# Second-layer top-4 expert choice rewritten with match_replace on padded score tiles, with tail and row-list steps reordered on the vector engine

A Trainium2 kernel in raw Bass, reviewed for correctness before it was run.

## The reference

~~~python
import numpy as np
import jax
import jax.numpy as jnp
def _softmax(x, axis=-1):
    return jax.nn.softmax(x, axis=axis)
def _gelu(x):
    return jax.nn.gelu(x, approximate=True)
def _silu(x):
    return jax.nn.silu(x)
def _sigmoid(x):
    return jax.nn.sigmoid(x)
def _layernorm(x, axis=-1, eps=1e-05):
    m = jnp.mean(x, axis=axis, keepdims=True)
    v = jnp.var(x, axis=axis, keepdims=True)
    return (x - m) / jnp.sqrt(v + eps)
def _scatter_add(tgt, idx, src, axis=0):
    return tgt.at[idx].add(src)
def _segment_sum(src, seg, n):
    return jax.ops.segment_sum(src, seg, n)
kernel_name = 'mk_seq_postln_d2_jaxref_r8_7d7fcf'
def setup_inputs(seed: int=0):
    np.random.seed(seed)
    _w = jnp.asarray
    def _L0_attn_setup():
        import jax, jax.numpy as jnp
        import numpy as np
        D_MODEL = 128
        NHEAD = 16
        HEAD_DIM = D_MODEL // NHEAD
        MAX_POS = 256
        def _rope_tables(seq_len, dim):
            inv_freq = 1.0 / 10000.0 ** (jnp.arange(0, dim, 2, dtype=jnp.float32) / dim)
            t = jnp.arange(seq_len, dtype=jnp.float32)[:, None]
            freqs = t * inv_freq[None, :]
            emb = jnp.concatenate([freqs, freqs], axis=-1)
            return (jnp.cos(emb), jnp.sin(emb))
        def _rotate_half(x):
            x1, x2 = jnp.split(x, 2, axis=-1)
            return jnp.concatenate([-x2, x1], axis=-1)
        def _apply_rope(x, cos, sin):
            c = cos[None, :, None, :]
            s = sin[None, :, None, :]
            return x * c + _rotate_half(x) * s
        key = jax.random.key(seed)
        ks = jax.random.split(key, 9)
        B, L, D = (4, 256, D_MODEL)
        lim = 1.0 / np.sqrt(D)
        def lin(k):
            kw, kb = jax.random.split(k)
            W = jax.random.uniform(kw, (D, D), jnp.float32, -lim, lim)
            b = jax.random.uniform(kb, (D,), jnp.float32, -lim, lim)
            return (W, b)
        Wq, bq = lin(ks[0])
        Wk, bk = lin(ks[1])
        Wv, bv = lin(ks[2])
        Wo, bo = lin(ks[3])
        x = jax.random.normal(ks[4], (B, L, D), jnp.float32)
        return {'x': x, 'Wq': Wq, 'bq': bq, 'Wk': Wk, 'bk': bk, 'Wv': Wv, 'bv': bv, 'Wo': Wo, 'bo': bo}
    _L0_attn_in = _L0_attn_setup()
    def _L0_ffn_setup():
        import jax, jax.numpy as jnp
        import numpy as np
        CAPACITY_FACTOR = 1.0
        key = jax.random.key(seed)
        ks = jax.random.split(key, 5)
        B, S, D, E, F = (2, 256, 128, 8, 512)
        x = jax.random.normal(ks[0], (B, S, D), dtype=jnp.float32)
        Ws = jax.random.normal(ks[1], (D, E), dtype=jnp.float32) * (1.0 / np.sqrt(D))
        bs = jnp.zeros((E,), dtype=jnp.float32)
        W1 = jax.random.normal(ks[2], (E, D, F), dtype=jnp.float32) * (1.0 / np.sqrt(D))
        b1 = jnp.zeros((E, F), dtype=jnp.float32)
        W2 = jax.random.normal(ks[3], (E, F, D), dtype=jnp.float32) * (1.0 / np.sqrt(F))
        b2 = jnp.zeros((E, D), dtype=jnp.float32)
        return {'x': x, 'Ws': Ws, 'bs': bs, 'W1': W1, 'b1': b1, 'W2': W2, 'b2': b2}
    _L0_ffn_in = _L0_ffn_setup()
    def _L1_attn_setup():
        import jax, jax.numpy as jnp
        import numpy as np
        DIM = 128
        HEADS = 16
        DIM_HEAD = DIM // HEADS
        LATENT = DIM // 4
        SCALE = DIM_HEAD ** (-0.5)
        key = jax.random.key(seed)
        ks = jax.random.split(key, 8)
        B, S = (2, 256)
        init = lambda k, shape, fan_in: jax.random.normal(k, shape, jnp.float32) * fan_in ** (-0.5)
        return {'x': jax.random.normal(ks[0], (B, S, DIM), jnp.float32), 'Wq': init(ks[1], (DIM, DIM), DIM), 'bq': jnp.zeros((DIM,), jnp.float32), 'Wl': init(ks[2], (DIM, LATENT), DIM), 'bl': jnp.zeros((LATENT,), jnp.float32), 'Wk': init(ks[3], (LATENT, DIM), LATENT), 'bk': jnp.zeros((DIM,), jnp.float32), 'Wv': init(ks[4], (LATENT, DIM), LATENT), 'bv': jnp.zeros((DIM,), jnp.float32), 'Wo': init(ks[5], (DIM, DIM), DIM), 'bo': jnp.zeros((DIM,), jnp.float32)}
    _L1_attn_in = _L1_attn_setup()
    def _L1_ffn_setup():
        import jax, jax.numpy as jnp
        import numpy as np
        B, L, D = (4, 64, 128)
        E, TOP_K = (16, 4)
        F = 4 * D
        key = jax.random.key(seed)
        ks = jax.random.split(key, 6)
        scale = 0.02
        return {'x': jax.random.normal(ks[0], (B, L, D), jnp.float32), 'keys': jax.random.normal(ks[1], (E, D), jnp.float32), 'w1': jax.random.normal(ks[2], (E, F, D), jnp.float32) * scale, 'b1': jnp.zeros((E, F), jnp.float32), 'w2': jax.random.normal(ks[3], (E, D, F), jnp.float32) * scale, 'b2': jnp.zeros((E, D), jnp.float32), 'rw': jax.random.normal(ks[4], (E, D), jnp.float32) * scale, 'rb': jnp.zeros((E,), jnp.float32)}
    _L1_ffn_in = _L1_ffn_setup()
    _d = {'L0_attn_x': _L0_attn_in['x'], 'L0_attn_Wq': _L0_attn_in['Wq'], 'L0_attn_bq': _L0_attn_in['bq'], 'L0_attn_Wk': _L0_attn_in['Wk'], 'L0_attn_bk': _L0_attn_in['bk'], 'L0_attn_Wv': _L0_attn_in['Wv'], 'L0_attn_bv': _L0_attn_in['bv'], 'L0_attn_Wo': _L0_attn_in['Wo'], 'L0_attn_bo': _L0_attn_in['bo'], 'L0_ffn_Ws': _L0_ffn_in['Ws'], 'L0_ffn_bs': _L0_ffn_in['bs'], 'L0_ffn_W1': _L0_ffn_in['W1'], 'L0_ffn_b1': _L0_ffn_in['b1'], 'L0_ffn_W2': _L0_ffn_in['W2'], 'L0_ffn_b2': _L0_ffn_in['b2'], 'L1_attn_Wq': _L1_attn_in['Wq'], 'L1_attn_bq': _L1_attn_in['bq'], 'L1_attn_Wl': _L1_attn_in['Wl'], 'L1_attn_bl': _L1_attn_in['bl'], 'L1_attn_Wk': _L1_attn_in['Wk'], 'L1_attn_bk': _L1_attn_in['bk'], 'L1_attn_Wv': _L1_attn_in['Wv'], 'L1_attn_bv': _L1_attn_in['bv'], 'L1_attn_Wo': _L1_attn_in['Wo'], 'L1_attn_bo': _L1_attn_in['bo'], 'L1_ffn_keys': _L1_ffn_in['keys'], 'L1_ffn_w1': _L1_ffn_in['w1'], 'L1_ffn_b1': _L1_ffn_in['b1'], 'L1_ffn_w2': _L1_ffn_in['w2'], 'L1_ffn_b2': _L1_ffn_in['b2'], 'L1_ffn_rw': _L1_ffn_in['rw'], 'L1_ffn_rb': _L1_ffn_in['rb']}
    _x0 = _d['L0_attn_x']
    _d['L0_attn_x'] = jax.random.normal(jax.random.fold_in(jax.random.key(seed), 1), (8, 256, 128), dtype=_x0.dtype)
    del _x0
    return _d
def reference(L0_attn_x, L0_attn_Wq, L0_attn_bq, L0_attn_Wk, L0_attn_bk, L0_attn_Wv, L0_attn_bv, L0_attn_Wo, L0_attn_bo, L0_ffn_Ws, L0_ffn_bs, L0_ffn_W1, L0_ffn_b1, L0_ffn_W2, L0_ffn_b2, L1_attn_Wq, L1_attn_bq, L1_attn_Wl, L1_attn_bl, L1_attn_Wk, L1_attn_bk, L1_attn_Wv, L1_attn_bv, L1_attn_Wo, L1_attn_bo, L1_ffn_keys, L1_ffn_w1, L1_ffn_b1, L1_ffn_w2, L1_ffn_b2, L1_ffn_rw, L1_ffn_rb):
    def _L0_attn_ref(x, Wq, bq, Wk, bk, Wv, bv, Wo, bo):
        import jax, jax.numpy as jnp
        import numpy as np
        D_MODEL = 128
        NHEAD = 16
        HEAD_DIM = D_MODEL // NHEAD
        MAX_POS = 256
        def _rope_tables(seq_len, dim):
            inv_freq = 1.0 / 10000.0 ** (jnp.arange(0, dim, 2, dtype=jnp.float32) / dim)
            t = jnp.arange(seq_len, dtype=jnp.float32)[:, None]
            freqs = t * inv_freq[None, :]
            emb = jnp.concatenate([freqs, freqs], axis=-1)
            return (jnp.cos(emb), jnp.sin(emb))
        def _rotate_half(x):
            x1, x2 = jnp.split(x, 2, axis=-1)
            return jnp.concatenate([-x2, x1], axis=-1)
        def _apply_rope(x, cos, sin):
            c = cos[None, :, None, :]
            s = sin[None, :, None, :]
            return x * c + _rotate_half(x) * s
        B, L, D = x.shape
        H, hd = (NHEAD, HEAD_DIM)
        q = (x @ Wq.T + bq).reshape(B, L, H, hd)
        k = (x @ Wk.T + bk).reshape(B, L, H, hd)
        v = (x @ Wv.T + bv).reshape(B, L, H, hd)
        cos, sin = _rope_tables(L, hd)
        q = _apply_rope(q, cos, sin)
        k = _apply_rope(k, cos, sin)
        scores = jnp.einsum('bqhd,bkhd->bhqk', q, k) / np.sqrt(hd).astype(np.float32)
        attn = jax.nn.softmax(scores, axis=-1)
        out = jnp.einsum('bhqk,bkhd->bqhd', attn, v).reshape(B, L, D)
        return out @ Wo.T + bo
    def _L0_ffn_ref(x, Ws, bs, W1, b1, W2, b2):
        import jax, jax.numpy as jnp
        import numpy as np
        CAPACITY_FACTOR = 1.0
        B, S, D = x.shape
        E = Ws.shape[1]
        N = B * S
        k = int(CAPACITY_FACTOR * N / E)
        xf = x.reshape(N, D)
        route_prob = jax.nn.softmax(xf @ Ws + bs, axis=-1).T
        route_vals, routes = jax.lax.top_k(route_prob, k)
        xin = xf[routes]
        h = jax.nn.gelu(jnp.einsum('ekd,edf->ekf', xin, W1) + b1[:, None, :])
        out = jnp.einsum('ekf,efd->ekd', h, W2) + b2[:, None, :]
        out = out * route_vals[..., None]
        final = jnp.zeros((N, D), dtype=x.dtype).at[routes.reshape(-1)].add(out.reshape(-1, D))
        return final.reshape(B, S, D)
    def _L1_attn_ref(x, Wq, bq, Wl, bl, Wk, bk, Wv, bv, Wo, bo):
        import jax, jax.numpy as jnp
        import numpy as np
        DIM = 128
        HEADS = 16
        DIM_HEAD = DIM // HEADS
        LATENT = DIM // 4
        SCALE = DIM_HEAD ** (-0.5)
        B, S, D = x.shape
        H, Dh = (HEADS, DIM_HEAD)
        q = (x @ Wq + bq).reshape(B, S, H, Dh)
        latent = x @ Wl + bl
        k = (latent @ Wk + bk).reshape(B, S, H, Dh)
        v = (latent @ Wv + bv).reshape(B, S, H, Dh)
        scores = jnp.einsum('bihd,bjhd->bhij', q, k) * SCALE
        attn = jax.nn.softmax(scores, axis=-1)
        out = jnp.einsum('bhij,bjhd->bihd', attn, v).reshape(B, S, D)
        out = out @ Wo + bo
        return out
    def _L1_ffn_ref(x, keys, w1, b1, w2, b2, rw, rb):
        import jax, jax.numpy as jnp
        import numpy as np
        B, L, D = (4, 64, 128)
        E, TOP_K = (16, 4)
        F = 4 * D
        diff = x[:, :, None, :] - keys
        dist2 = jnp.sum(diff * diff, axis=-1)
        logits = -dist2 + jnp.einsum('bld,ed->ble', x, rw) + rb
        topv, topi = jax.lax.top_k(logits, TOP_K)
        w = jax.nn.softmax(topv, axis=-1)
        hidden = jax.nn.gelu(jnp.einsum('bld,efd->blef', x, w1) + b1, approximate=False)
        exp_out = jnp.einsum('blef,edf->bled', hidden, w2) + b2
        sel = jnp.take_along_axis(exp_out, topi[..., None], axis=2)
        fused = jnp.sum(w[..., None] * sel, axis=2)
        return fused
    x = L0_attn_x
    x = _layernorm(x + _L0_attn_ref(x, L0_attn_Wq, L0_attn_bq, L0_attn_Wk, L0_attn_bk, L0_attn_Wv, L0_attn_bv, L0_attn_Wo, L0_attn_bo), axis=-1)
    x = _layernorm(x + _L0_ffn_ref(x, L0_ffn_Ws, L0_ffn_bs, L0_ffn_W1, L0_ffn_b1, L0_ffn_W2, L0_ffn_b2), axis=-1)
    x = _layernorm(x + _L1_attn_ref(x, L1_attn_Wq, L1_attn_bq, L1_attn_Wl, L1_attn_bl, L1_attn_Wk, L1_attn_bk, L1_attn_Wv, L1_attn_bv, L1_attn_Wo, L1_attn_bo), axis=-1)
    x = _layernorm(x + _L1_ffn_ref(x, L1_ffn_keys, L1_ffn_w1, L1_ffn_b1, L1_ffn_w2, L1_ffn_b2, L1_ffn_rw, L1_ffn_rb), axis=-1)
    return x
_drawn_inputs = setup_inputs
def setup_inputs(seed=0):
    import zlib
    import numpy as np
    out = dict(_drawn_inputs(seed))
    spreads = {'L0_ffn_bs': (0.0, 0.1),
     'L0_ffn_b1': (0.0, 0.294),
     'L0_ffn_b2': (0.0, 0.1),
     'L1_attn_bq': (0.0, 0.411),
     'L1_attn_bl': (0.0, 0.1),
     'L1_attn_bk': (0.0, 2.0),
     'L1_attn_bv': (0.0, 0.1),
     'L1_attn_bo': (0.0, 0.1),
     'L1_ffn_b1': (0.0, 0.347),
     'L1_ffn_b2': (0.0, 0.1),
     'L1_ffn_rb': (0.0, 2.0)}
    factors = {'L0_attn_Wq': 2.75,
     'L0_attn_bq': 8.0,
     'L0_attn_Wk': 2.672,
     'L0_attn_bk': 8.0,
     'L1_ffn_rw': 8.0}
    for name, (base, spread) in spreads.items():
        noise = np.random.default_rng([zlib.crc32(name.encode()), seed]).standard_normal(out[name].shape)
        drawn = base * np.exp(spread * noise) if base else spread * noise
        out[name] = jnp.asarray(drawn.astype(out[name].dtype))
    for name, factor in factors.items():
        out[name] = (out[name] * factor).astype(out[name].dtype)
    return out
~~~

## The kernel before

This version passed the check below.

Parts that the change does not touch are left out, as marked.

~~~python
from contextlib import ExitStack
import numpy as np
import concourse.bass as bass
from concourse import mybir
F32 = mybir.dt.float32
F16 = mybir.dt.float16
BF16 = mybir.dt.bfloat16
I32 = mybir.dt.int32
ALU = mybir.AluOpType
ACT = mybir.ActivationFunctionType
AX = mybir.AxisListType
P = 128
TOK = 2048
NT = TOK // P
L = 256
NB = TOK // L
H = 16
HD = 8
HP = 32
NJ = H // 4
NROW = 3 * HD
MUNIT = 64.0
SCALE = float(np.float32(1.0) / np.sqrt(np.float32(HD)))
EPS = 1e-5
E0, E1 = 8, 16
F = 512
NF = F // P
CAP = TOK // E0
TOPK = 4
LAT = 32
CH = 512
NROWS = [E0 * NT, E1 * NT]
KT = [n // P for n in NROWS]
NJT = [E0 * CAP // P, TOK * TOPK // P]
NPAIR = NJT[1] + E1 - 1
RING, XRING = 32, 8
NIB = 6
NWORD = (NPAIR + NIB - 1) // NIB
NPK = NWORD * NIB
ROWS = TOK
XW = [P + E0 + 1, P + 2 * E1]
EARLY = 12
TURN = [(0, 4), (4, 8), (8, 12), (12, 14), (14, 16)]
WB, W2AT = F, F + NF
WROW = W2AT + F
FIRST, LAST = -6, 4
NBITS = 30
# ... lines 48 to 58 left out
TURNS = {p: [t for t in range(NJT[1]) if turn_step(t) == p] for p in range(-1, NPAIR + 4)}
LISTS = {p: [t for t in range(NJT[1]) if list_step(t) == p] for p in range(-1, NPAIR + 4)}
def program(nc, d):
    ctx = ExitStack()
    with ctx:
        def sb(name, shape, dt=F32):
            return ctx.enter_context(nc.sbuf_tensor(name, shape, dt))
        def sem(name):
            return ctx.enter_context(nc.semaphore(name))
# ... lines 68 to 82 left out
        XB = sb("XB", [P, NT, P])
# ... lines 84 to 96 left out
        X = sb("X", [P, NT, P])
        XT = sb("XT", [P, TOK])
        Y = sb("Y", [P, NT, P])
# ... lines 100 to 115 left out
        QT = [queries[:, 512 * i:512 * i + 512].bitcast(F16).rearrange("p (j l) -> p j l", j=NJ) for i in range(2)]
# ... lines 117 to 122 left out
        OT = queries[:, 1024:2048].rearrange("p (a b l) -> p a b l", a=2, b=2)
        rden = sb("rden", [P, 2, 16])
        on = sb("on", [P, 2, H, HD])
        oxT = sb("oxT", [P, L])
        lg = sb("lg", [P, NT, E1])
        pr = sb("pr", [P, NT, E1])
        pr0 = pr[:, :, :].rearrange("p t e -> p (t e)")[:, 0:P]
        prob_of = [pr0.rearrange("p (t e) -> p t e", e=E0), pr[:, :, :]]
        gate = sb("gate", [P, NT, 2 * E1])
        dest = gate[:, :, E1:2 * E1]
        row_base = sb("row_base", [P, NT])
        gtm = sb("gtm", [P, NT, E1])
        eqm = sb("eqm", [P, NT, E1])
        eqb = sb("eqb", [P, NT, E0], BF16)
        cum = [sb(f"cum{i}", [P, NT, E1 // 2 + E1]) for i in range(2)]
        cmp_ = sb("cmp", [P, NT, E1])
        score = cmp_[:, :, 0:E1]
        cnt = sb("cnt", [P, E0], BF16)
        prT = sb("prT", [P, P])
        passed = [sb(f"passed{c}", [P, P], BF16) for c in range(3)]
        same_col = sb("same_col", [P, P], BF16)
        col = sb("col", [P, NT])
        col2 = sb("col2", [P, NT])
        xsq = XB[:, :, :]
        xn2 = sb("xn2", [P, NT])
        top8 = sb("top8", [P, NT, 8])
        thr = sb("thr", [P, 1])
        warm = sb("warm", [P, 1])
        eps = sb("eps", [P, 1])
        thr_wide = sb("thr_wide", [P, P])
        cand = sb("cand", [P, 4])
        need = sb("need", [P, E0])
        gateT = keys[0:E1, 0:TOK]
        W = sb("W", [P, E1, WROW])
        flat = prob[:, :, :, :].rearrange("p a b c -> p (a b c)")
# ... lines 158 to 164 left out
        hid2 = queries[:, :].rearrange("p (s f c) -> p s f c", s=4, f=NF)
        xsT2 = keys[:, :].rearrange("p (t c) -> p t c", c=P)
        yo2 = augs[:, :].rearrange("p (t c) -> p t c", c=P)
        owned = rt[:, :].rearrange("p (t a e) -> p t a e", a=2, e=E1)
        zero = sb("zero", [P, P + E1])
        Wflat = W[:, :, :].rearrange("p e r -> p (e r)")
        own_sum = Wflat[:, E0 * WROW:E0 * WROW + TOK].rearrange("p (t c) -> p t c", c=P)
        sum_of = [Y[:, :, :], XB[:, :, :], own_sum]
        slice_of = [Y[:, :, :], XB[:, :, :], XT[:, :].rearrange("p (t c) -> p t c", c=P),
                    keys[:, TOK:2 * TOK].rearrange("p (t c) -> p t c", c=P)]
        n_slice = sb("n_slice", [P, 4], I32)
        n_tiles = sb("n_tiles", [P, 4])
        n_below = cmp_[:, 0:15, :].rearrange("p t e -> p (t e)").rearrange("p (k j) -> p k j", k=TOPK - 1)
        at_pair = eqm[:, 0:6, :].rearrange("p t e -> p (t e)")[:, 0:NPK]
        weighted = gtm[:, 0:6, :].rearrange("p t e -> p (t e)")[:, 0:NPK]
        triX = sb("triX", [P, P + 1], BF16)
        triC = sb("triC", [P, P + 1], BF16)
        before = sb("before", [P, P], BF16)
        ends = sb("ends", [P, 2, 2])
        dexp = sb("dexp", [P, 2, P], F16)
        slot_in = sb("slot_in", [P, P], F16)
        tile_at = sb("tile_at", [P, NPK])
        slot_at = sb("slot_at", [P, NJT[1]])
        expert_at = sb("expert_at", [P, 2])
        nibble = sb("nibble", [P, NIB])
        selz = sb("selz", [P, 1 + E1 * NT], BF16)
        nrow = sb("nrow", [P, 2], BF16)
        lo = sb("lo", [P, 2])
# ... lines 193 to 195 left out
        RH = sb("RH", [P, 2, P + 2], F16)
# ... lines 197 to 205 left out
        bank = [ctx.enter_context(nc.psum_tensor(f"bank{i}", [P, 512], F32)) for i in range(8)]
# ... lines 207 to 284 left out
        w_in = sem("w_in")
        sel_ready = sem("sel_ready")
        rh_done = sem("rh_done")
        nrow_ready = sem("nrow_ready")
# ... lines 289 to 294 left out
        xs_in = [sem("xs_in0"), sem("xs_in1")]
        odd_back = sem("odd_back")
        even_back = [sem(f"even_back{i}") for i in range(4)]
        own_back = [sem(f"own_back{i}") for i in range(4)]
        ind_ready = sem("ind_ready")
        list_done = sem("list_done")
        lstep = sem("lstep")
        idx_ready = sem("idx_ready")
        w1_ready = sem("w1_ready")
        gathered = [sem(f"gathered{i}") for i in range(4)]
        scattered = [sem(f"scattered{i}") for i in range(4)]
        rank_step = sem("rank_step")
        slice_back = [sem(f"slice_back{i}") for i in range(TOPK - 2)]
        end_back = [sem(f"end_back{i}") for i in range(4)]
        slot_open = sem("slot_open")
        tp_done = sem("tp_done")
        xsT_ready = sem("xsT_ready")
        h_done = sem("h_done")
        gelu_done = sem("gelu_done")
        eo_done = sem("eo_done")
        yo_ready = sem("yo_ready")
        gcol_ready = sem("gcol_ready")
        out_done = sem("out_done")
        row_ind = sem("row_ind")
        row_list = sem("row_list")
# ... lines 320 to 331 left out
        N_FIRST, N_CONST, N_WEIGHT = 3, 14, 15
        def qk_of(lay, par):
            return (qk, rt1)[par] if lay == 1 else qk
        def st_bank(b, v):
            return bank[(STB + S1B)[v % 4] if last_batch(b) else STB[v % 2]]
# ... lines 337 to 402 left out
        def build_aug(engine, lay, b, par):
# ... lines 404 to 410 left out
            A = aug[par]
            s4 = v4(qk_of(lay, par) if lay == 1 else rt1)
            one = ones[:, 0:HD].unsqueeze(1).unsqueeze(1).to_broadcast([P, H, 2, HD])
            for t in range(2):
# ... lines 415 to 424 left out
                else:
                    engine.tensor_scalar(qout, qin, 1.0, None, ALU.mult).then_inc(split_step, 1)
                engine.tensor_scalar(kout, kin, 1.0, None, ALU.mult).then_inc(split_step, 1)
            engine.memset(A[:, :, 0:H, NROW:NROW + 2], 0.0)
            engine.wait_ge(split_step, 4 * g + 4)
# ... lines 430 to 436 left out
        def _(sp):
# ... lines 438 to 443 left out
            sp.dma_start(X[:, :, :], d["x"].rearrange("(t p) c -> p t c", p=P)).then_inc(x_in, 16)
            sp.dma_start(XT[:, 2 * L:TOK], d["xT"][:, 2 * L:TOK]).then_inc(x_in, 16)
            for lay in range(2):
                sp.dma_start(bo[lay][:, :], d[f"bo{lay}"].to_broadcast([P, P])).then_inc(weights_in, 16)
# ... lines 448 to 488 left out
            def tokens_out(lay):
                E = (E0 + 1, 2 * E1)[lay]
                sp.wait_ge(tail_dve, 3 * lay + 1)
                sp.wait_ge(tail_pool, 2 * lay + 2)
                at = slice(0, EARLY)
                sp.dma_start(tiles(xs[lay][0:P * EARLY, 0:P]), X[:, at, :]).then_inc(xs_in[lay], 16)
                tail_normalised(sp, lay)
                at = slice(EARLY, NT)
                sp.dma_start(tiles(xs[lay][P * EARLY:TOK, 0:P]), X[:, at, :]).then_inc(xs_in[lay], 16)
                sp.wait_ge(gate_ready, lay + 1)
                if lay == 1:
                    sp.wait_ge(rank_step, 12)
                sp.dma_start(tiles(xs[lay][0:TOK, P:P + E]), gate[:, :, 0:E]).then_inc(xs_in[lay], 16)
            def sums_in():
                for q in (2, 3):
# ... lines 504 to 514 left out
            def choices_in():
                for k in range(TOPK - 1):
# ... lines 517 to 521 left out
                    for c in range(4):
                        at = slice(4 * c, 4 * c + 4)
                        landing = slice_back[k] if k < 2 else even_back[c]
                        sp.dma_start(slice_of[k][:, at, :],
                                     runs(d["parts"][TOK * k:TOK * k + TOK, :])[:, at, :]).then_inc(landing, 16)
                for q in range(4):
                    sp.wait_ge(sent[q], 4 * NJT[1])
                for c in range(4):
                    at = slice(4 * c, 4 * c + 4)
                    sp.dma_start(slice_of[TOPK - 1][:, at, :],
                                 runs(d["parts"][TOK * (TOPK - 1):TOK * TOPK, :])[:, at, :]).then_inc(end_back[c], 16)
            sp.wait_ge(x_in, 32)
            batches_in(0)
# ... lines 535 to 550 left out
        def _(pool):
# ... lines 552 to 563 left out
            def build_vaug(lay, b, par):
# ... lines 565 to 570 left out
                one = ones[:, 0:HD].unsqueeze(1).unsqueeze(1).to_broadcast([P, 2, H, HD])
                nc.gpsimd.tensor_tensor(vaug[par][:, :, :, 0:HD], v, one, ALU.mult).then_inc(vaug_ready, 1)
            def stream_and_bias(lay):
                nc.gpsimd.tensor_tensor(XB[:, :, :], X[:, :, :], bo[lay][:, :].unsqueeze(1).to_broadcast([P, NT, P]),
                                        ALU.add).then_inc(xb_ready, 1)
            def scale(n):
                t0, t1 = norm_tiles(n)
                pool.wait_ge(var_ready, n + 1)
                nc.gpsimd.tensor_scalar(mv[:, t0:t1, 1], mv[:, t0:t1, 1], EPS, None, ALU.add).then_inc(rstd_ready, 1)
                pool.wait_ge(rstd_ready, n + 1)
                nc.gpsimd.tensor_tensor(rstd[:, t0:t1], mv[:, t0:t1, 1], mhalf[:, t0:t1], ALU.pow).then_inc(scale_ready, 1)
            def scale_and_shift(n):
                t0, t1 = norm_tiles(n)
                scale(n)
                m = join_before(n)
                nc.gpsimd.tensor_scalar(nmr[:, t0:t1], mv[:, t0:t1, 0], -1.0, None, ALU.mult).then_inc(neg_ready, 1)
                pool.wait_ge(neg_ready, 2 * m + 1)
                pool.wait_ge(scale_ready, n + 1)
                nc.gpsimd.tensor_tensor(nmr[:, t0:t1], nmr[:, t0:t1], rstd[:, t0:t1], ALU.mult).then_inc(neg_ready, 1)
            def tail_normalise(lay):
                scale(7 * lay)
# ... lines 592 to 597 left out
            def tail_squares(n, t0, t1):
# ... lines 599 to 601 left out
                else:
                    pool.wait_ge(tail_dve, 6)
                nc.gpsimd.tensor_tensor(xsq[:, t0:t1, :], X[:, t0:t1, :], X[:, t0:t1, :], ALU.mult).then_inc(xsq_ready, 1)
            def pool_iteration(lay, i, par):
                build_vaug(lay, i, par)
# ... lines 607 to 610 left out
            def pool_slots(j, s):
# ... lines 612 to 618 left out
                if is_tile(j - 4):
# ... lines 620 to 625 left out
                    if 4 <= j - 4 < NJT[0] - 2:
                        nc.gpsimd.indirect_dma_start(sums_d[sum_buffer(j - 4)], to, slot, None,
                                                     compute_op=ALU.add).then_inc(here, 16)
                    else:
                        nc.gpsimd.indirect_dma_start(sums_d[sum_buffer(j - 4)], to, slot, None).then_inc(here, 16)
            def row_gather(t):
                q = t % XRING
# ... lines 633 to 636 left out
                pool.sem_inc(slot_open)
                nc.gpsimd.indirect_dma_start(xg[:, q, :], None, xs[1], bass.IndirectOffsetOnAxis(idx_g[:, t:t + 1], 0)
                                             ).then_inc(fetched[q], 16)
            def row_scatter(t):
                if t >= 4:
                    pool.wait_ge(sent[t % 4], 16 * (t // 4))
                pool.wait_ge(pair_added, min(t + E1, NPAIR))
                pool.sem_inc(slot_open)
                nc.gpsimd.indirect_dma_start(d["parts"], bass.IndirectOffsetOnAxis(idx_s[:, t:t + 1], 0),
                                             yo2[:, t % RING, :], None).then_inc(sent[t % 4], 16)
            def place_of_each_choice(n):
                Z = E1 // 2
                at, m = (slice(0, EARLY), slice(EARLY, NT))[n], (EARLY, NT - EARLY)[n]
                pool.wait_ge(sel_ready, n + 2)
                nc.gpsimd.tensor_scalar(cum[0][:, at, Z:Z + E1],
                                        selz[:, 1:1 + E1 * NT].rearrange("p (e t) -> p t e", t=NT)[:, at, :], float(TOK),
                                        None, ALU.mult).then_inc(rank_step, 1)
                for r in range(4):
                    a, sh = r % 2, 1 << r
                    pool.wait_ge(rank_step, 6 * n + r + 1)
                    nc.gpsimd.tensor_tensor(cum[1 - a][:, at, Z:Z + E1], cum[a][:, at, Z:Z + E1],
                                            cum[a][:, at, Z - sh:Z + E1 - sh], ALU.add).then_inc(rank_step, 1)
                pool.wait_ge(rank_step, 6 * n + 5)
                nc.gpsimd.tensor_tensor(dest[:, at, :], cum[0][:, at, Z:Z + E1],
                                        row_base[:, at].unsqueeze(2).to_broadcast([P, m, E1]),
                                        ALU.add).then_inc(rank_step, 1)
            pool.wait_ge(first_in, 16 * N_FIRST)
            for lay in range(2):
                if lay == 0:
# ... lines 666 to 668 left out
                    pool.wait_ge(weights_in, 16 * N_WEIGHT)
                else:
                    for c in range(4):
                        scale_and_shift(join_group(c))
# ... lines 673 to 704 left out
        def _(pe):
# ... lines 706 to 1019 left out
            def slot_table(lay):
                K = KT[lay]
                pe.wait_ge(sel_ready, 2 * lay + 1)
                for k in range(K):
                    nc.tensor.matmul(bank[4 + k][:, 0:P + 1], selz[:, 1 + P * k:1 + P * k + P], triX[:, :], start=True,
# ... lines 1025 to 1196 left out
        def _(act):
# ... lines 1198 to 1375 left out
            for lay in range(2):
# ... lines 1377 to 1402 left out
                E = (E0, E1)[lay]
# ... lines 1404 to 1424 left out
        def _(dve):
# ... lines 1426 to 1440 left out
            def dve_iteration(lay, i, par, front_on, tail_on):
                g = i + NB * lay
                nxt = 1 - par
                for u in range(16):
# ... lines 1445 to 1447 left out
                    nc.vector.tensor_reduce(m_at, bank[S1B[u % 2]][:, :].rearrange("p (j k) -> p j k", j=2), AX.X,
                                            ALU.max).then_inc(s1_used, 1)
                    if u == 1 and tail_on:
                        norm(lay, i - 2, 0)
# ... lines 1452 to 1457 left out
                dve.wait_ge(s1_used, 16 * g + 16)
                nc.vector.tensor_scalar(mneg[:, :, :], mx[:, :, :], -1.0 / MUNIT, None, ALU.mult).then_inc(m_step, 1)
                dve.wait_ge(m_step, 2 * g + 1)
                nc.vector.tensor_copy(aug[par][:, :, 0:H, NROW], mneg[:, :, :]).then_inc(m_step, 1)
# ... lines 1462 to 1486 left out
            def norm(lay, b, pair):
# ... lines 1488 to 1498 left out
                last.then_inc(on_ready, 1)
            def tail_variance(lay, n):
                t0, t1 = norm_tiles(n)
                dve.wait_ge(batch_stats, NB * lay + NB - 2 + n)
# ... lines 1503 to 1516 left out
            def tail_before(lay, i, u):
                if i == NB and u == 0:
                    tail_variance(lay, 0)
                    tail_scale(lay, 0)
                    if lay == 1:
# ... lines 1522 to 1527 left out
            def tail_after(lay, i, u):
                if i == NB and u == 11:
                    tail_evac(lay, 1)
                    tail_variance(lay, 1)
                    tail_scale(lay, 1)
                    tail_evac(lay, 2)
                    if lay == 1:
                        dve.wait_ge(xsq_ready, 1)
                        step(nc.vector.tensor_reduce(xn2[:, 0:EARLY], xsq[:, 0:EARLY, :], AX.X, ALU.add))
                if i == NB + 1 and u == 4:
                    if lay == 0:
                        soft_logits(0)
                        soft_scaled(0)
                    else:
                        choice_scores(0)
                        choice_above(0)
                        choice_ties(0, 0, 2)
                if i == NB + 1 and u == 11:
                    tail_variance(lay, 2)
                    if lay == 1:
                        choice_ties(0, 2, 4)
                    tail_scale(lay, 2)
                    if lay == 1:
                        choice_marked(0)
                    tail_evac(lay, 4)
            def join_statistics(n):
                t0 = 4 * (n % 4)
                for t in range(t0, t0 + 4):
                    last = nc.vector.bn_stats(stats[:, t, :], Y[:, t, :])
                step(last)
                for t in range(t0, t0 + 4):
                    last = nc.vector.bn_aggr(mv[:, t, :], stats[:, t, :])
                last.then_inc(var_ready, 1)
            def join_normalise(n):
                t0 = 4 * (n % 4)
                if n < 4:
# ... lines 1564 to 1567 left out
                last.then_inc(join_dve, 1)
            def bc(ap, m, E):
                return ap.unsqueeze(2).to_broadcast([P, m, E])
            def soft_logits(n):
                at, m = (slice(0, EARLY), slice(EARLY, NT))[n], (EARLY, NT - EARLY)[n]
                lgv = lg[:, at, 0:E0]
                dve.wait_ge(lg_done, n + 1)
                raw = (bank[M5], bank[2])[n][:, 0:m * E0].rearrange("p (t e) -> p t e", e=E0)
                step(nc.vector.tensor_tensor(lgv, raw, bs0[:, :].unsqueeze(1).to_broadcast([P, m, E0]), ALU.add))
                step(nc.vector.tensor_reduce(col[:, at], lgv, AX.X, ALU.max))
                nc.vector.tensor_tensor(lgv, lgv, bc(col[:, at], m, E0), ALU.subtract).then_inc(lsh_ready, 1)
            def soft_scaled(n):
                at, m = (slice(0, EARLY), slice(EARLY, NT))[n], (EARLY, NT - EARLY)[n]
# ... lines 1581 to 1583 left out
                step(nc.vector.reciprocal(col2[:, at], col2[:, at]))
                nc.vector.tensor_tensor(prv, prv, bc(col2[:, at], m, E0), ALU.mult).then_inc(prob_ready, 1)
            def select_first_layer():
                E = E0
# ... lines 1588 to 1612 left out
                with nc.allow_low_precision(reason="counts up to 16"):
                    nc.vector.tensor_reduce(cnt[:, 0:E], by_e(gtm[:, :, 0:E]), AX.X, ALU.add).then_inc(cnt_ready, 1)
                nc.vector.tensor_copy(eqb[:, :, :], eqm[:, :, 0:E]).then_inc(tie_ready, 1)
                dve.wait_ge(count_done, NBITS // 2 + 1)
                step(nc.vector.tensor_scalar(need[:, :], bank[6][:, 0:E], -1.0, float(CAP), ALU.mult, ALU.add))
                dve.wait_ge(rank_done, 1)
                rank = bank[7][:, 0:NT * E].rearrange("p (t e) -> p t e", e=E)
                step(nc.vector.tensor_tensor(cmp_[:, :, 0:E], rank, need[:, :].unsqueeze(1).to_broadcast([P, NT, E]),
                                             ALU.is_le))
                step(nc.vector.tensor_tensor(cmp_[:, :, 0:E], cmp_[:, :, 0:E], eqm[:, :, 0:E], ALU.mult))
                step(nc.vector.tensor_tensor(gtm[:, :, 0:E], gtm[:, :, 0:E], cmp_[:, :, 0:E], ALU.add))
                nc.vector.tensor_copy(selz[:, 1:1 + E * NT].rearrange("p (e t) -> p e t", t=NT),
                                      by_e(gtm[:, :, 0:E])).then_inc(sel_ready, 1)
            def choice_tiles(n):
                return (slice(0, EARLY), slice(EARLY, NT))[n], (EARLY, NT - EARLY)[n]
            def choice_scores(n):
                at, m = choice_tiles(n)
                sc = score[:, at, :]
                dve.wait_ge(lg_done, 2 + n + 1)
                raw = (bank[M5], bank[2])[n][:, 0:m * E1].rearrange("p (t e) -> p t e", e=E1)
                step(nc.vector.tensor_tensor(sc, raw, br1[:, :].unsqueeze(1).to_broadcast([P, m, E1]), ALU.add))
                step(nc.vector.tensor_tensor(sc, sc, bc(xn2[:, at], m, E1), ALU.subtract))
                for t in range(at.start, at.stop):
                    last = nc.vector.max(top8[:, t, :], score[:, t, :])
                step(last)
                nc.vector.tensor_tensor(lg[:, at, :], sc, bc(top8[:, at, 0], m, E1), ALU.subtract).then_inc(lsh_ready, 1)
            def choice_above(n):
                at, m = choice_tiles(n)
                low = bc(top8[:, at, TOPK - 1], m, E1)
                step(nc.vector.tensor_tensor(gtm[:, at, :], score[:, at, :], low, ALU.is_gt))
                step(nc.vector.tensor_tensor(eqm[:, at, :], score[:, at, :], low, ALU.is_equal))
                step(nc.vector.tensor_reduce(col[:, at], gtm[:, at, :], AX.X, ALU.add))
                step(nc.vector.tensor_scalar(col[:, at], col[:, at], -1.0, float(TOPK), ALU.mult, ALU.add))
            def choice_ties(n, first, last):
                at, m = choice_tiles(n)
                Z = E1 // 2
                if first == 0:
                    step(nc.vector.tensor_copy(cum[0][:, at, Z:Z + E1], eqm[:, at, :]))
                for r in range(first, last):
                    a, sh = r % 2, 1 << r
                    step(nc.vector.tensor_tensor(cum[1 - a][:, at, Z:Z + E1], cum[a][:, at, Z:Z + E1],
                                                 cum[a][:, at, Z - sh:Z + E1 - sh], ALU.add))
            def choice_marked(n):
                at, m = choice_tiles(n)
                Z = E1 // 2
                step(nc.vector.tensor_tensor(score[:, at, :], cum[0][:, at, Z:Z + E1], bc(col[:, at], m, E1), ALU.is_le))
                step(nc.vector.tensor_tensor(eqm[:, at, :], eqm[:, at, :], score[:, at, :], ALU.mult))
            def choice_written(n):
                at, m = choice_tiles(n)
                step(nc.vector.tensor_tensor(gtm[:, at, :], gtm[:, at, :], eqm[:, at, :], ALU.add))
                nc.vector.tensor_copy(selz[:, 1:1 + E1 * NT].rearrange("p (e t) -> p e t", t=NT)[:, :, at],
                                      gtm[:, at, :].rearrange("p t e -> p e t")).then_inc(sel_ready, 1)
            def select_second_layer():
                choice_written(0)
                dve.wait_ge(xsq_ready, 2)
                step(nc.vector.tensor_reduce(xn2[:, EARLY:NT], xsq[:, EARLY:NT, :], AX.X, ALU.add))
                choice_scores(1)
                choice_above(1)
                choice_ties(1, 0, 4)
                choice_marked(1)
                choice_written(1)
                dve.wait_ge(sel_ready, 3)
                dve.wait_ge(lexp_ready, 4)
                step(nc.vector.tensor_tensor(gtm[:, :, :], gtm[:, :, :], pr[:, :, :], ALU.mult))
                step(nc.vector.tensor_reduce(col2[:, :], gtm[:, :, :], AX.X, ALU.add))
                step(nc.vector.reciprocal(col2[:, :], col2[:, :]))
                nc.vector.tensor_tensor(gate[:, :, 0:E1], gtm[:, :, :], bc(col2[:, :], NT, E1),
                                        ALU.mult).then_inc(gate_ready, 1)
            def sums_added(c):
                at = slice(4 * c, 4 * c + 4)
                dve.wait_ge(even_back[c], 16)
                step(nc.vector.tensor_tensor(X[:, at, :], X[:, at, :], Y[:, at, :], ALU.add))
                dve.wait_ge(own_back[c], 16)
                step(nc.vector.tensor_tensor(Y[:, at, :], X[:, at, :], own_sum[:, at, :], ALU.add))
            def layers_joined():
                bias_split(slice(3 * P, 4 * P), 7)
# ... lines 1689 to 1735 left out
            def count_tiles():
                for k in range(TOPK - 1):
                    n = E1 - TOPK + k
                    last = nc.vector.tensor_scalar(n_below[:, k, n:NPAIR], at_pair[:, n:NPAIR], n + 0.5, None,
                                                   ALU.is_le, ALU.add, accum_out=n_tiles[:, k:k + 1])
                step(last)
                n = slice(0, TOPK - 1)
                step(nc.vector.tensor_scalar(n_slice[:, n], n_tiles[:, n], 3.0, None, ALU.add))
                step(nc.vector.tensor_scalar(n_slice[:, n], n_slice[:, n], 508, None, ALU.bitwise_and))
                nc.vector.tensor_scalar(n_slice[:, n], n_slice[:, n], 4.0, None, ALU.mult).then_inc(count_ready, 1)
            def slot_table(lay):
                K, J = KT[lay], NJT[lay]
# ... lines 1748 to 1752 left out
                    last = nc.vector.tensor_copy(RH[:, k, 0:P], bank[4 + k][:, 0:P])
                dve.wait_ge(lo_done, lay + 1)
                step(nc.vector.tensor_copy(lo[:, 0:K], bank[6][:, 8:8 + K]))
                if lay == 0:
                    nc.vector.tensor_tensor(lom[:, 0, 0:J], lo[:, 0:1].to_broadcast([P, J]), tile_at[:, 0:J],
                                            ALU.subtract).then_inc(first_listed, 1)
                    dve.wait_ge(first_listed, 1)
                    return
                step(nc.vector.tensor_tensor(lom[:, 0:K, 0:J], lo[:, 0:K].unsqueeze(2).to_broadcast([P, K, J]),
                                             tile_at[:, 0:J].unsqueeze(1).to_broadcast([P, K, J]), ALU.subtract))
                row_indicator(0)
                row_indicator(1)
                step(nc.vector.tensor_scalar(lo_tile[:, :], lo[:, :], float(TOK * TOPK - 1), None, ALU.min))
                step(nc.vector.tensor_scalar(lo_tile[:, :], lo_tile[:, :], TOK * TOPK - P, None, ALU.bitwise_and))
                step(nc.vector.tensor_tensor(first_pair[:, :], lo_tile[:, :], expert_at[:, :], ALU.add))
                for k in range(K):
                    last = nc.vector.tensor_scalar(indj[:, k, :], tile_at[:, :], first_pair[:, k:k + 1], None, ALU.is_ge)
                last.then_inc(indj_ready, 1)
                row_listed(0)
                row_indicator(2)
                row_listed(1)
                row_indicator(3)
                dve.wait_ge(ej_done, 1)
                step(nc.vector.tensor_copy(at_pair, bank[6][:, P:P + NPK]))
                step(nc.vector.tensor_tensor(weighted.rearrange("p (w i) -> p w i", i=NIB),
                                             at_pair.rearrange("p (w i) -> p w i", i=NIB),
                                             nibble[:, :].unsqueeze(1).to_broadcast([P, NWORD, NIB]), ALU.mult))
                with nc.allow_low_precision(reason="whole numbers under 2 to the 24th"):
                    nc.vector.tensor_reduce(packed[:, 0:NWORD], weighted.rearrange("p (w i) -> p w i", i=NIB), AX.X,
                                            ALU.add).then_inc(pairs_ready, 1)
                row_listed(2)
                row_indicator(4)
                row_listed(3)
                row_indicator(5)
                row_listed(4)
                row_listed(5)
            def row_indicator(t):
                if t >= 2:
                    dve.wait_ge(row_list, t - 1)
                for c in range(KT[1]):
                    last = nc.vector.tensor_scalar(ind[:, t % 2, c, :], slot_in[:, :], lom[:, c, t:t + 1], None, ALU.is_ge)
                last.then_inc(row_ind, 1)
            def row_listed(t):
                q = t % 2
                dve.wait_ge(row_list, t + 1)
                nc.vector.tensor_scalar(hit[:, q, :], bank[4 + q][:, 0:P], slot_at[:, t:t + 1], bank[4 + q][:, P:P + 1],
                                        ALU.is_le, ALU.add, accum_out=tok[:, q, :]).then_inc(lstep, 1)
                nc.vector.tensor_copy(slot_expert[:, t:t + 1], bank[4 + q][:, P + 1:P + 2]).then_inc(lstep, 1)
                dve.wait_ge(lstep, NJT[0] + 2 * t + 2)
                nc.vector.tensor_copy(idx_g[:, t:t + 1], tok[:, q, :]).then_inc(row_ready, 1)
            def row_owned(t):
                at = owned[:, t % RING, :, :]
                row_fetched(dve, t)
                nc.vector.scalar_tensor_tensor(out=at, in0=tile_at[:, 0:E1].unsqueeze(1).to_broadcast([P, 2, E1]),
                                               scalar=slot_expert[:, t:t + 1],
                                               in1=xg[:, t % XRING, P:P + 2 * E1].rearrange("p (a e) -> p a e", a=2),
                                               op0=ALU.is_equal, op1=ALU.mult).then_inc(own_ready, 1)
                if t % 8 < 7:
                    return
# ... lines 1812 to 1857 left out
            def dve_slots(j, s):
                if is_tile(j + 4):
                    q = s % 2
                    dve.wait_ge(list_done, j + 5)
                    nc.vector.tensor_scalar(hit[:, q, :], bank[4 + q][:, 0:P], slot_at[:, j + 4:j + 5],
                                            bank[4 + q][:, P:P + 1], ALU.is_le, ALU.add,
                                            accum_out=tok[:, q, :]).then_inc(lstep, 1)
                    dve.wait_ge(lstep, j + 5)
                    nc.vector.tensor_copy(idx_g[:, s % 4:s % 4 + 1], tok[:, q, :]).then_inc(idx_ready, 1)
                if is_tile(j + 6):
                    wait_for(dve, list_done, j + 5)
                    nc.vector.tensor_scalar(ind[:, s % 2, 0, :], slot_in[:, :], lom[:, 0, j + 6:j + 7], None,
                                            ALU.is_ge).then_inc(ind_ready, 1)
                if is_tile(j + 2):
                    q, q8, e = (s + 2) % 4, (s + 2) % 8, (j + 2) // (CAP // P)
                    dve.wait_ge(gathered[q], 4 * (j + 2 - q) + 16)
                    landed(dve, j - 6, q)
                    nc.vector.tensor_copy(idx_s[:, q8:q8 + 1], xg[:, q, P + E0:P + E0 + 1])
                    wait_for(dve, yo_ready, j - 5)
                    nc.vector.tensor_copy(gcol[:, q8:q8 + 1], xg[:, q, P + e:P + e + 1]).then_inc(gcol_ready, 1)
            nc.vector.memset(selz[:, 0:1], 0.0)
            nc.vector.memset(eps[:, :], EPS)
            for i in range(2):
                nc.vector.memset(cum[i][:, :, 0:E1 // 2], 0.0)
            nc.vector.memset(bsplit[:, :], 0.0).then_inc(rows_ready, 1)
            nc.vector.memset(latT[:, :], 1.0).then_inc(zeroed, 1)
            def bias_next(ins, n):
                ins.then_inc(bias_step, 1)
                dve.wait_ge(bias_step, n)
            def bias_split(at, done):
                bias_next(nc.vector.tensor_copy(bpart[0][:, at], braw[:, at]), done + 1)
                bias_next(nc.vector.tensor_tensor(brest[:, at], braw[:, at], bpart[0][:, at], ALU.subtract), done + 2)
                bias_next(nc.vector.tensor_copy(bpart[1][:, at], brest[:, at]), done + 3)
                bias_next(nc.vector.tensor_tensor(bpart[2][:, at], brest[:, at], bpart[1][:, at], ALU.subtract), done + 4)
                bias_next(nc.vector.tensor_scalar(brest[:, at], bpart[0][:, at], ident[0:3, 0:1], None, ALU.mult), done + 5)
                for r in range(1, 3):
                    out = bsplit[0:3, :] if r == 2 else brest
                    bias_next(nc.vector.scalar_tensor_tensor(out=out[:, at], in0=bpart[r][:, at], scalar=ident[0:3, r:r + 1],
                                                             in1=brest[:, at], op0=ALU.mult, op1=ALU.add), done + 5 + r)
# ... lines 1897 to 1930 left out
def shape_constants():
# ... lines 1932 to 1937 left out
    wide = lambda v: np.tile(v.astype(np.float32)[None, :], (P, 1))
    rows = np.arange(E1 * NT)
    first = (rows % NT == 0) & (rows > 0)
    return {
# ... lines 1942 to 1952 left out
        "c_bits": np.tile(bit[None, :], (P, 1)),
# ... lines 1954 to 1956 left out
def kernel(**inputs):
# ... lines 1958 to 1996 left out
    for name, v in arrays.items():
        d[name] = nc.dram_tensor("in_" + name, v.shape, mybir.dt.from_np(v.dtype), kind="ExternalInput").ap()
    d["xs0"] = nc.dram_tensor("xs0", (ROWS, XW[0]), F32, kind="Internal").ap()
    d["xs1"] = nc.dram_tensor("xs1", (TOK, XW[1]), F32, kind="Internal").ap()
    for par in range(3):
        d[f"sum0{par}"] = nc.dram_tensor(f"sum0{par}", (ROWS, P), F32, kind="Internal").ap()
    d["parts"] = nc.dram_tensor("parts", (TOPK * TOK, P), F32, kind="Internal").ap()
    d["out"] = nc.dram_tensor("out", (TOK, P), F32, kind="ExternalOutput").ap()
# ... lines 2005 to 2008 left out
~~~

## The change

The second layer's top-4 choice used a comparison chain with tie ranking by prefix sums. It becomes one `match_replace` per token tile, which overwrites the four chosen scores with `TAKEN`. The four unused match values are set to `OFF` and matched against four padding columns, so ties still go to the lowest expert index. Pool ranks the choices directly from the marked tiles on a new semaphore, `taken`. Softmax scaling, the first choice write and the first row listing move to points where the vector engine would otherwise wait.

~~~diff
--- before.py
+++ after.py
@@ -19,8 +19,9 @@
 HP = 32
 NJ = H // 4
 NROW = 3 * HD
 MUNIT = 64.0
+OFF, TAKEN = 3.0e38, float(np.finfo(np.float32).max)
 SCALE = float(np.float32(1.0) / np.sqrt(np.float32(HD)))
 EPS = 1e-5
 E0, E1 = 8, 16
 F = 512
@@ -131,13 +132,14 @@
         gate = sb("gate", [P, NT, 2 * E1])
         dest = gate[:, :, E1:2 * E1]
         row_base = sb("row_base", [P, NT])
         gtm = sb("gtm", [P, NT, E1])
-        eqm = sb("eqm", [P, NT, E1])
+        eqm = sb("eqm", [P, NT, E1 + TOPK])
         eqb = sb("eqb", [P, NT, E0], BF16)
         cum = [sb(f"cum{i}", [P, NT, E1 // 2 + E1]) for i in range(2)]
-        cmp_ = sb("cmp", [P, NT, E1])
+        cmp_ = sb("cmp", [P, NT, E1 + TOPK])
         score = cmp_[:, :, 0:E1]
+        marked = eqm[:, :, :]
         cnt = sb("cnt", [P, E0], BF16)
         prT = sb("prT", [P, P])
         passed = [sb(f"passed{c}", [P, P], BF16) for c in range(3)]
         same_col = sb("same_col", [P, P], BF16)
@@ -173,9 +175,9 @@
         slice_of = [Y[:, :, :], XB[:, :, :], XT[:, :].rearrange("p (t c) -> p t c", c=P),
                     keys[:, TOK:2 * TOK].rearrange("p (t c) -> p t c", c=P)]
         n_slice = sb("n_slice", [P, 4], I32)
         n_tiles = sb("n_tiles", [P, 4])
-        n_below = cmp_[:, 0:15, :].rearrange("p t e -> p (t e)").rearrange("p (k j) -> p k j", k=TOPK - 1)
+        n_below = cmp_[:, 0:12, :].rearrange("p t e -> p (t e)").rearrange("p (k j) -> p k j", k=TOPK - 1)
         at_pair = eqm[:, 0:6, :].rearrange("p t e -> p (t e)")[:, 0:NPK]
         weighted = gtm[:, 0:6, :].rearrange("p t e -> p (t e)")[:, 0:NPK]
         triX = sb("triX", [P, P + 1], BF16)
         triC = sb("triC", [P, P + 1], BF16)
@@ -303,8 +305,9 @@
         w1_ready = sem("w1_ready")
         gathered = [sem(f"gathered{i}") for i in range(4)]
         scattered = [sem(f"scattered{i}") for i in range(4)]
         rank_step = sem("rank_step")
+        taken = sem("taken")
         slice_back = [sem(f"slice_back{i}") for i in range(TOPK - 2)]
         end_back = [sem(f"end_back{i}") for i in range(4)]
         slot_open = sem("slot_open")
         tp_done = sem("tp_done")
@@ -646,12 +649,11 @@
                                              yo2[:, t % RING, :], None).then_inc(sent[t % 4], 16)
             def place_of_each_choice(n):
                 Z = E1 // 2
                 at, m = (slice(0, EARLY), slice(EARLY, NT))[n], (EARLY, NT - EARLY)[n]
-                pool.wait_ge(sel_ready, n + 2)
-                nc.gpsimd.tensor_scalar(cum[0][:, at, Z:Z + E1],
-                                        selz[:, 1:1 + E1 * NT].rearrange("p (e t) -> p t e", t=NT)[:, at, :], float(TOK),
-                                        None, ALU.mult).then_inc(rank_step, 1)
+                pool.wait_ge(taken, (EARLY, NT)[n])
+                nc.gpsimd.tensor_scalar(cum[0][:, at, Z:Z + E1], marked[:, at, 0:E1], TAKEN, float(TOK), ALU.is_equal,
+                                        ALU.mult).then_inc(rank_step, 1)
                 for r in range(4):
                     a, sh = r % 2, 1 << r
                     pool.wait_ge(rank_step, 6 * n + r + 1)
                     nc.gpsimd.tensor_tensor(cum[1 - a][:, at, Z:Z + E1], cum[a][:, at, Z:Z + E1],
@@ -1536,20 +1538,20 @@
                         step(nc.vector.tensor_reduce(xn2[:, 0:EARLY], xsq[:, 0:EARLY, :], AX.X, ALU.add))
                 if i == NB + 1 and u == 4:
                     if lay == 0:
                         soft_logits(0)
+                    else:
+                        choice_scores(0)
+                if i == NB + 1 and u == 11:
+                    tail_variance(lay, 2)
+                    if lay == 0:
                         soft_scaled(0)
                     else:
-                        choice_scores(0)
-                        choice_above(0)
-                        choice_ties(0, 0, 2)
-                if i == NB + 1 and u == 11:
-                    tail_variance(lay, 2)
-                    if lay == 1:
-                        choice_ties(0, 2, 4)
+                        choice_taken(0, 8)
                     tail_scale(lay, 2)
                     if lay == 1:
-                        choice_marked(0)
+                        choice_taken(8, EARLY)
+                        choice_written(0)
                     tail_evac(lay, 4)
             def join_statistics(n):
                 t0 = 4 * (n % 4)
                 for t in range(t0, t0 + 4):
@@ -1635,46 +1637,26 @@
                 for t in range(at.start, at.stop):
                     last = nc.vector.max(top8[:, t, :], score[:, t, :])
                 step(last)
                 nc.vector.tensor_tensor(lg[:, at, :], sc, bc(top8[:, at, 0], m, E1), ALU.subtract).then_inc(lsh_ready, 1)
-            def choice_above(n):
-                at, m = choice_tiles(n)
-                low = bc(top8[:, at, TOPK - 1], m, E1)
-                step(nc.vector.tensor_tensor(gtm[:, at, :], score[:, at, :], low, ALU.is_gt))
-                step(nc.vector.tensor_tensor(eqm[:, at, :], score[:, at, :], low, ALU.is_equal))
-                step(nc.vector.tensor_reduce(col[:, at], gtm[:, at, :], AX.X, ALU.add))
-                step(nc.vector.tensor_scalar(col[:, at], col[:, at], -1.0, float(TOPK), ALU.mult, ALU.add))
-            def choice_ties(n, first, last):
-                at, m = choice_tiles(n)
-                Z = E1 // 2
-                if first == 0:
-                    step(nc.vector.tensor_copy(cum[0][:, at, Z:Z + E1], eqm[:, at, :]))
-                for r in range(first, last):
-                    a, sh = r % 2, 1 << r
-                    step(nc.vector.tensor_tensor(cum[1 - a][:, at, Z:Z + E1], cum[a][:, at, Z:Z + E1],
-                                                 cum[a][:, at, Z - sh:Z + E1 - sh], ALU.add))
-            def choice_marked(n):
-                at, m = choice_tiles(n)
-                Z = E1 // 2
-                step(nc.vector.tensor_tensor(score[:, at, :], cum[0][:, at, Z:Z + E1], bc(col[:, at], m, E1), ALU.is_le))
-                step(nc.vector.tensor_tensor(eqm[:, at, :], eqm[:, at, :], score[:, at, :], ALU.mult))
+            def choice_taken(first, last):
+                step(nc.vector.memset(top8[:, first:last, TOPK:8], OFF))
+                for t in range(first, last):
+                    nc.vector.match_replace(marked[:, t, :], top8[:, t, :], cmp_[:, t, :], TAKEN).then_inc(taken, 1)
             def choice_written(n):
                 at, m = choice_tiles(n)
-                step(nc.vector.tensor_tensor(gtm[:, at, :], gtm[:, at, :], eqm[:, at, :], ALU.add))
-                nc.vector.tensor_copy(selz[:, 1:1 + E1 * NT].rearrange("p (e t) -> p e t", t=NT)[:, :, at],
-                                      gtm[:, at, :].rearrange("p t e -> p e t")).then_inc(sel_ready, 1)
+                dve.wait_ge(taken, (EARLY, NT)[n])
+                nc.vector.tensor_scalar(selz[:, 1:1 + E1 * NT].rearrange("p (e t) -> p t e", t=NT)[:, at, :],
+                                        marked[:, at, 0:E1], TAKEN, None, ALU.is_equal).then_inc(sel_ready, 1)
             def select_second_layer():
-                choice_written(0)
                 dve.wait_ge(xsq_ready, 2)
                 step(nc.vector.tensor_reduce(xn2[:, EARLY:NT], xsq[:, EARLY:NT, :], AX.X, ALU.add))
                 choice_scores(1)
-                choice_above(1)
-                choice_ties(1, 0, 4)
-                choice_marked(1)
+                choice_taken(EARLY, NT)
                 choice_written(1)
-                dve.wait_ge(sel_ready, 3)
                 dve.wait_ge(lexp_ready, 4)
-                step(nc.vector.tensor_tensor(gtm[:, :, :], gtm[:, :, :], pr[:, :, :], ALU.mult))
+                step(nc.vector.scalar_tensor_tensor(out=gtm[:, :, :], in0=marked[:, :, 0:E1], scalar=TAKEN, in1=pr[:, :, :],
+                                                    op0=ALU.is_equal, op1=ALU.mult))
                 step(nc.vector.tensor_reduce(col2[:, :], gtm[:, :, :], AX.X, ALU.add))
                 step(nc.vector.reciprocal(col2[:, :], col2[:, :]))
                 nc.vector.tensor_tensor(gate[:, :, 0:E1], gtm[:, :, :], bc(col2[:, :], NT, E1),
                                         ALU.mult).then_inc(gate_ready, 1)
@@ -1761,15 +1743,15 @@
                 step(nc.vector.tensor_tensor(lom[:, 0:K, 0:J], lo[:, 0:K].unsqueeze(2).to_broadcast([P, K, J]),
                                              tile_at[:, 0:J].unsqueeze(1).to_broadcast([P, K, J]), ALU.subtract))
                 row_indicator(0)
                 row_indicator(1)
+                row_listed(0)
                 step(nc.vector.tensor_scalar(lo_tile[:, :], lo[:, :], float(TOK * TOPK - 1), None, ALU.min))
                 step(nc.vector.tensor_scalar(lo_tile[:, :], lo_tile[:, :], TOK * TOPK - P, None, ALU.bitwise_and))
                 step(nc.vector.tensor_tensor(first_pair[:, :], lo_tile[:, :], expert_at[:, :], ALU.add))
                 for k in range(K):
                     last = nc.vector.tensor_scalar(indj[:, k, :], tile_at[:, :], first_pair[:, k:k + 1], None, ALU.is_ge)
                 last.then_inc(indj_ready, 1)
-                row_listed(0)
                 row_indicator(2)
                 row_listed(1)
                 row_indicator(3)
                 dve.wait_ge(ej_done, 1)
@@ -1876,8 +1858,9 @@
                     wait_for(dve, yo_ready, j - 5)
                     nc.vector.tensor_copy(gcol[:, q8:q8 + 1], xg[:, q, P + e:P + e + 1]).then_inc(gcol_ready, 1)
             nc.vector.memset(selz[:, 0:1], 0.0)
             nc.vector.memset(eps[:, :], EPS)
+            nc.vector.memset(cmp_[:, :, E1:E1 + TOPK], OFF)
             for i in range(2):
                 nc.vector.memset(cum[i][:, :, 0:E1 // 2], 0.0)
             nc.vector.memset(bsplit[:, :], 0.0).then_inc(rows_ready, 1)
             nc.vector.memset(latT[:, :], 1.0).then_inc(zeroed, 1)
~~~

## The check

The check is the build for the chip, then a run in the instruction-level simulator with its race detector on. The run must end, and the outputs must be finite and agree with the reference within bounds. The ways it can end:

A. it passes
B. a data race: two accesses to the same memory (SBUF, PSUM or DRAM) that nothing orders, a PSUM bank conflict among them
C. a semaphore race: a wait that different increments can meet, or an increment or clear that is not ordered with a wait and can change what the wait sees
D. deadlock or hang: instructions wait on each other for ever, whether the build finds the cycle, the simulator stops, or the run times out
E. NaN or inf turns up in an output or on the way
F. wrong values: finite, but they differ from the reference by more than the check allows
G. a read of memory that was never written or still holds another tile's data, or an access out of bounds
H. the build refuses the kernel: no space, an operand or instruction that the hardware rules do not allow, or a check of the builder such as low-precision accumulation
I. the chip stops the program with an error

## The review, before the run

**Shapes and aliases.** `n_below` was 15·16 = 240 elements and is now 12·20 = 240, so it still splits into 3 × 80, with NPAIR = 79. `at_pair` needs NPK = 14·6 = 84 of the 6·20 = 120 elements available. `weighted` stays on the unchanged `gtm`. The pads of `cmp_` are set once. The layer-0 lines shown touch only `0:E`, and `count_tiles` overwrites the pads only after the last choice.

**match_replace.** The match list is four real maxima plus four `OFF`. `OFF` differs from `TAKEN`, so a replaced element cannot match again. Both are finite fp32 and the pads never enter arithmetic. Duplicate scores should consume successive occurrences, which is `top_k` order. The max writes, the score write and the `OFF` memset are each closed by `step`. This satisfies the Trainium skill's VectorE page, which says the pipeline drain does not make a same-engine read-after-write safe.

**Counts.**
- `taken` rises 8, then 4, then 4. The waits at 12 and 16 on Pool and DVE are exact.
- `sel_ready` goes 1 in layer 0, then 2 and 3 in layer 1. PE waits for `2 * lay + 1` = 3.
- `rank_step` still gives six per part, and SP waits for 12.

**cum.** DVE now only zeroes the left pads and Pool owns the rest. Pool's first operation fills the centre before the rounds read it.

**selz.** The early `choice_written(0)` follows layer 0's `lo_done` wait, so PE has finished with the layer-0 contents.

**Moved steps.** `soft_scaled(0)` at u = 11 delays `prob_ready` 1. The transpose into the single `prT` should need both parts, so no cycle is visible. `row_listed(0)` now waits for `row_list` 1 before `indj_ready` is raised. That deadlocks only if PE waits for `indj_ready` before its first list. The indicators were already issued ahead of `indj`, so list-first on PE is the likely order. `bank[4]` is reused only for list 2.

**Least trusted: eqm after the choice.** `marked` is all of `eqm`, and Pool now reads it: `nc.gpsimd.tensor_scalar(cum[0][:, at, Z:Z + E1], marked[:, at, 0:E1], TAKEN, ...)`. For n = 0 this covers tiles 0 to 11. Before the change Pool read `selz`, which nothing overwrites afterwards.

In `slot_table(1)` DVE runs `nc.vector.tensor_copy(at_pair, bank[6][:, P:P + NPK])`. `at_pair` is the first 84 elements of `eqm`, that is tiles 0 to 3 and four columns of tile 4. This is a write after Pool's read of the same bytes.

An order needs a chain from Pool's first ranking operation to DVE. `taken` runs from DVE to Pool only. `rank_step` is visibly awaited by Pool and by SP (`sp.wait_ge(rank_step, 12)`). SP's gate DMA leads to Pool's gathers, and DVE sees `fetched` only in `row_owned`, after `at_pair`. The wait just before the copy, `dve.wait_ge(ej_done, 1)`, is PE's answer to DVE's own `indj_ready`. The row lists are also a DVE–PE loop.

`xsq_ready` 2 would help only if Pool ranks part 0 before the second `tail_squares`. The squares need only `tail_dve` 6, so they most likely come first. In practice Pool finishes long before the copy, but that is timing and not an order. No visible line makes DVE wait for that read, and a happens-before detector would report it.

**Remaining.** The tiles grow by 512 bytes per partition in a kernel that aliases heavily, so space is a small risk. One more semaphore is unlikely to matter.

Chances: A 0.34, B 0.46, C 0.01, D 0.05, E 0.01, F 0.04, G 0.02, H 0.06, I 0.01.

Forecast: B

## The result

The version failed with a data race.

~~~text
RaceCondition: Single-core race (core 0)
WRITE(eqm) without proper synchronization with prior op READ(eqm) which is Pool instruction #291, but this WRITE is only synchronized with Pool instructions through #290.
Prior Instruction I-1053 :  PL TensorScalarPtr wait:S[taken]>=12 out=[dt.float32@cum0_set+8:[[384, 128], [24, 12], [1, 16]]] in=[dt.float32@eqm_set:[[320, 128], [20, 12], [1, 16]], 340282346638528860000000000000000000000, 2048] op0=AluOpType.is_equal reverse0=False op1=AluOpType.mult reverse1=False apply_transpose=False is_tensor_scalar_addr=False is_scalar_tensor_tensor=False is_tensor_tensor_scan=False negate_second_output=False  update:S[rank_step]++1
Current Instruction I-14815 : DVE TensorCopy wait:S[ej_done]>=1 out=[dt.float32@eqm_set:[[320, 128], [1, 84]]] in=[dt.float32@bank6_set+128:[[512, 128], [1, 84]]]  update:S[rstep]++1
~~~

## The repair

A later version passed the same check. Against the failing version:

~~~diff
--- before.py
+++ after.py
@@ -171,19 +171,19 @@
         zero = sb("zero", [P, P + E1])
         Wflat = W[:, :, :].rearrange("p e r -> p (e r)")
         own_sum = Wflat[:, E0 * WROW:E0 * WROW + TOK].rearrange("p (t c) -> p t c", c=P)
         sum_of = [Y[:, :, :], XB[:, :, :], own_sum]
         slice_of = [Y[:, :, :], XB[:, :, :], XT[:, :].rearrange("p (t c) -> p t c", c=P),
                     keys[:, TOK:2 * TOK].rearrange("p (t c) -> p t c", c=P)]
         n_slice = sb("n_slice", [P, 4], I32)
         n_tiles = sb("n_tiles", [P, 4])
         n_below = cmp_[:, 0:12, :].rearrange("p t e -> p (t e)").rearrange("p (k j) -> p k j", k=TOPK - 1)
-        at_pair = eqm[:, 0:6, :].rearrange("p t e -> p (t e)")[:, 0:NPK]
+        at_pair = lg[:, 0:6, :].rearrange("p t e -> p (t e)")[:, 0:NPK]
         weighted = gtm[:, 0:6, :].rearrange("p t e -> p (t e)")[:, 0:NPK]
         triX = sb("triX", [P, P + 1], BF16)
         triC = sb("triC", [P, P + 1], BF16)
         before = sb("before", [P, P], BF16)
         ends = sb("ends", [P, 2, 2])
         dexp = sb("dexp", [P, 2, P], F16)
         slot_in = sb("slot_in", [P, P], F16)
         tile_at = sb("tile_at", [P, NPK])
         slot_at = sb("slot_at", [P, NJT[1]])
~~~

## Why

The change gave `eqm` a new reader on another engine and left an old writer of the same bytes in place.

`marked = eqm[:, :, :]` is now the output of `match_replace`. Pool starts its ranking from it: `nc.gpsimd.tensor_scalar(cum[0][:, at, Z:Z + E1], marked[:, at, 0:E1], TAKEN, float(TOK), ALU.is_equal, ALU.mult)`. In the version before, Pool read `selz` at this point, and in the printed lines only DVE touched `eqm`. The later reuse `at_pair = eqm[:, 0:6, :]...[:, 0:NPK]` was then a same-engine matter, closed by `step`.

The message names this pair. The prior read is Pool #291, which waits for `taken>=12` and reads `[[320, 128], [20, 12], [1, 16]]`. That is tiles 0 to 11 with 16 of their 20 columns, so it is the call with n = 0.

The write is the DVE copy `step(nc.vector.tensor_copy(at_pair, bank[6][:, P:P + NPK]))`, over `[[320, 128], [1, 84]]`. The 84 elements cover tiles 0 to 3 in full and the first four columns of tile 4. The overlap is 4·16 + 4 = 68 elements per partition. The call with n = 1 reads tiles 12 to 15, from element 240 on, and does not meet the copy.

The semaphores order one direction only. `taken` runs from DVE to Pool, so the read follows the marking. After its read Pool increments `rank_step`, which in the printed lines is awaited by Pool itself and by SP (`sp.wait_ge(rank_step, 12)`).

DVE goes on through `choice_written(1)`, `slot_table(1)` and its exchange with PE, and waits for `ej_done` before the copy. None of those printed waits carries Pool's read. The tool says the write is synchronized with Pool only through #290, one instruction short. That fits `dve.wait_ge(xsq_ready, 2)` being the last news DVE has from Pool, with the second `tail_squares` as #290. Pool's order of calls is left out, so this identification is not settled.

The repair is one line: `at_pair = lg[:, 0:6, :].rearrange("p t e -> p (t e)")[:, 0:NPK]`. `lg` has 16 columns per tile, so six tiles hold 96 elements, enough for 84. The copy no longer touches `eqm`, so nothing printed overwrites the marked scores while Pool may still read them.

The new place needs its own order. `lg` is written by DVE in `choice_scores`, which signals `lsh_ready`. DVE then passes `dve.wait_ge(lexp_ready, 4)` in `select_second_layer`, well before `slot_table`. The reader's lines are left out, but this handshake is the visible order, and the passing run found no race there. This cures the fault and does not merely silence the check, because the two accesses no longer share bytes.

The repair leaves the rest of the change untouched: the padding, the `OFF` and `TAKEN` values, `n_below`, the `taken` counts, the moved `soft_scaled(0)` and the moved `row_listed(0)`. All of it passed in the later version, so none of these parts needed mending.

A `dve.wait_ge(rank_step, 1)` before the copy should also order the pair, since the first increment comes from this read (not run). The message names Pool's read as the prior instruction, so in the simulated run the read was issued before the write.

## On a chip

It could do harm: expert numbers written over marked scores never equal `TAKEN`, so a late Pool read would drop choices from the ranking and give wrong row places. The code makes this unlikely, because Pool's read, once Pool reaches it, waits for `taken` at 12 while DVE still has the second part, the slot table and a PE exchange ahead of it. That the order is not guaranteed rests on the code and on the Trainium skill's architecture overview, which calls unsynchronised access by independent engines a real hazard; no chip run is shown.

## The review in hindsight

The forecast was right and named the exact pair. The deciding step was under "Least trusted": it noted that Pool now reads `marked`, listed what later writes `eqm`, and reached `at_pair`. Its extent, "tiles 0 to 3 and four columns of tile 4", matches the 84 elements in the message.

It then looked for a chain from Pool back to DVE. It took each semaphore by direction: `taken` goes the wrong way, `rank_step` is visibly awaited by Pool and SP, and `ej_done` answers DVE's own signal. It also tested a backward link, `xsq_ready` 2, and judged that the squares probably come before the ranking. The tool's "only synchronized with Pool instructions through #290" fits that judgement.

The remaining doubts, on space, on the moved `row_listed(0)` and on the match semantics for these inputs, were cleared by the later version, which keeps all of those lines and passed; whether tied scores came up is not shown.

## What to carry to other kernels

When a change moves an engine's input to a different buffer, list every later write to that buffer through all its aliases, and find for each a wait or an explicit drain that carries the new reader's completion to the writer. A semaphore that the producer's write increments on completion orders that write before the read that waits for it; a later write from another engine than the reader needs an edge back. Scratch views that were safe because one engine did all the work and waited for its own steps lose that safety when a second engine starts reading, and moving the scratch to a buffer whose other accesses are already ordered with it can remove the conflict without a new wait.
